# A change to a kernel

A Trainium2 kernel in Tile for eight cores. Each change is traced through the code before it is run; then its result is given, and at the end why.

## The inputs

From the reference program:

~~~python
kernel_name = 'mk_sandwich_d1_jaxref_r8_c51f67'
~~~

The reference program's inputs, by name, type and shape, before any split over the cores:

~~~text
L0_attn_hidden_states: bfloat16 [1, 1024, 256]
L0_attn_q_a_w: bfloat16 [192, 256]
L0_attn_q_a_ln_w: bfloat16 [192]
L0_attn_q_b_w: bfloat16 [3072, 192]
L0_attn_kv_a_w: bfloat16 [1088, 256]
L0_attn_kv_a_ln_w: bfloat16 [64]
L0_attn_kv_b_w: bfloat16 [4096, 64]
L0_attn_o_w: bfloat16 [256, 2048]
L0_attn_sp_q_w: bfloat16 [256, 256]
L0_attn_sp_k_w: bfloat16 [256, 256]
L0_attn_sp_v_w: bfloat16 [256, 256]
L0_attn_sp_o_w: bfloat16 [256, 256]
L0_attn_gate_w: bfloat16 [2, 256]
L0_attn_gate_b: bfloat16 [2]
L0_ffn_up_kernel: bfloat16 [256, 1024]
L0_ffn_up_bias: bfloat16 [1024]
L0_ffn_down_kernel: bfloat16 [1024, 256]
L0_ffn_down_bias: bfloat16 [256]
~~~

## The kernel

This version passes the check below.

~~~python
import numpy as np
import ml_dtypes
from concourse import bass, mybir
BF = mybir.dt.bfloat16
F32 = mybir.dt.float32
I32 = mybir.dt.int32
ACT = mybir.ActivationFunctionType
OP = mybir.AluOpType
AX = mybir.AxisListType
ROWS = ("core_a", "core_b", "hbm")
GROUPS = [list(range(8))]
SC_MAIN = 192.0 ** -0.5
SC_PAT = 0.25
L_MIN, L_MAX = 1e-25, 1e25
def input_shard_spec():
    return {
        "L0_attn_hidden_states": (None, ROWS, None),
        "L0_attn_q_b_w": (ROWS, None),
        "L0_attn_kv_b_w": (ROWS, None),
        "L0_attn_o_w": (None, ROWS),
        "L0_attn_sp_q_w": (ROWS, None),
        "L0_attn_sp_k_w": (ROWS, None),
        "L0_attn_sp_v_w": (ROWS, None),
        "L0_ffn_up_kernel": (None, ROWS),
        "L0_ffn_down_kernel": (ROWS, None),
    }
def _rope_tables():
    inv = 1.0 / 10000.0 ** (np.arange(0, 64, 2, dtype=np.float32) / 64)
    ang = np.outer(inv, np.arange(1024, dtype=np.float32)).astype(np.float32)
    ang = np.tile(ang, (4, 1)).reshape(128, 2, 512)
    sign = np.where(np.arange(128) % 64 < 32, -1.0, 1.0)[:, None, None]
    return np.stack([np.cos(ang), sign * np.sin(ang)], 2).astype(ml_dtypes.bfloat16)
def kernel(tc, ins, outs):
    nc = tc.nc
    rope_d = nc.inline_tensor(_rope_tables(), name="rope_tab")
    pid = nc.sync.partition_id()
    with (
        tc.sbuf_pool(name="sb", bufs=1) as sb,
        tc.sbuf_pool(name="pp", bufs=8) as pp,
        tc.sbuf_pool(name="fb", bufs=2) as fb,
        tc.psum_pool(name="ps", bufs=3) as ps,
        tc.psum_pool(name="pb", bufs=1) as pb,
        tc.psum_pool(name="pa", bufs=1) as pa,
        tc.manual_schedule(),
    ):
        _body(tc, nc, ins, outs[0], rope_d, pid, sb, pp, fb, ps, pb, pa)
def _body(tc, nc, ins, out_d, rope_d, pid, sb, pp, fb, ps, pb, pa):
    def s_tile(shape=(128, 2, 512), dt=F32):
        return ps.tile(list(shape), dt, name="s", tag="s")
    def a_tile(shape, dt):
        return pa.tile(shape, dt, name="a", tag="a")
    def b_tile(shape=(128, 512), dt=F32):
        return pb.tile(list(shape), dt, name="b", tag="b")
    def T(shape, dt, name):
        return sb.tile(shape, dt, name=name)
    qa = ins["L0_attn_q_a_w"]
    kva = ins["L0_attn_kv_a_w"]
    qb = ins["L0_attn_q_b_w"]
    x = T([128, 256], BF, "x")
    w1 = T([128, 256], BF, "w1")
    w2 = T([128, 256], BF, "w2")
    w3 = T([128, 256], BF, "w3")
    w4 = T([128, 256], BF, "w4")
    qbn = T([128, 2, 192], BF, "qbn")
    qbp = T([128, 192], BF, "qbp")
    kvb = T([128, 4, 64], BF, "kvb")
    lnq = T([128, 2], BF, "lnq")
    lnk = T([128, 1], BF, "lnk")
    gb = T([128, 2], BF, "gb")
    rope = T([128, 2, 2, 512], BF, "rope")
    wq = T([128, 512], BF, "wq")
    ow = T([128, 2, 256], BF, "ow")
    spo = T([128, 2, 256], BF, "spo")
    ubias = T([1, 1024], BF, "ubias")
    dbias = T([1, 256], BF, "dbias")
    qln = ins["L0_attn_q_a_ln_w"]
    nc.scalar.preload_act_table_set("abs_reciprocal_sqrt_and_small")
    nc.sync.dma_start(out=x[:], in_=ins["L0_attn_hidden_states"][0, :, :])
    nc.scalar.dma_start(out=w3[34:66, :], in_=ins["L0_attn_sp_q_w"][:, :])
    nc.sync.dma_start(out=w1[:], in_=qa[0:128, :])
    nc.sync.dma_start(out=w2[0:64, :], in_=qa[128:192, :])
    nc.scalar.dma_start(out=w3[66:98, :], in_=ins["L0_attn_sp_k_w"][:, :])
    nc.scalar.dma_start(out=qbn[:], in_=qb[:, :].rearrange("(h r) c -> r h c", h=2)[0:128])
    for hh in range(2):
        nc.sync.dma_start(out=qbp[64 * hh:64 * hh + 64, :], in_=qb[192 * hh + 128:192 * hh + 192, :])
    nc.sync.dma_start(out=gb[:], in_=ins["L0_attn_gate_b"][:].unsqueeze(0).broadcast_to([128, 2]))
    nc.sync.dma_start(out=lnq[:, 0:1], in_=qln[0:128].unsqueeze(1))
    nc.sync.dma_start(out=lnq[0:64, 1:2], in_=qln[128:192].unsqueeze(1))
    kln = ins["L0_attn_kv_a_ln_w"]
    nc.sync.dma_start(out=w4[:], in_=kva[bass.ds(pid * 128 + 64, 128), :])
    nc.sync.dma_start(out=lnk[0:64, :], in_=kln[:].unsqueeze(1))
    nc.sync.dma_start(out=lnk[64:128, :], in_=kln[:].unsqueeze(1))
    nc.sync.dma_start(out=rope[:], in_=rope_d[:, :, :, :])
    idt = T([128, 128], BF, "idt")
    ident = idt[:]
    nc.gpsimd.memset(ident, 0.0)
    nc.gpsimd.affine_select(out=ident, in_=ident, compare_op=OP.not_equal, fill=1.0, base=0,
                            pattern=[[-1, 128]], channel_multiplier=1)
    nc.gpsimd.dma_start(out=w2[64:128, :], in_=kva[0:64, :])
    nc.gpsimd.dma_start(out=w3[2:34, :], in_=ins["L0_attn_sp_v_w"][:, :])
    nc.gpsimd.dma_start(out=w3[0:2, :], in_=ins["L0_attn_gate_w"][:, :])
    nc.gpsimd.dma_start(out=kvb[:], in_=ins["L0_attn_kv_b_w"][:, :].rearrange("(g d) c -> d g c", g=4))
    zt = T([128, 512], BF, "zt")
    nc.vector.memset(zt[:], 0.0)
    def warm(t, k, n=256):
        for _ in range(k):
            nc.tensor.matmul(t, lhsT=zt[:, 0:128], rhs=zt[:, 0:n], start=True, stop=True, skip_group_check=True)
    ones = T([1, 128], BF, "ones")
    eps5 = T([128, 1], F32, "eps5")
    eps6 = T([128, 1], F32, "eps6")
    vown = T([128, 72], BF, "vown")
    PQ = T([128, 1024], BF, "PQ")
    PK = T([128, 1024], BF, "PK")
    wTp = T([128, 2, 256], BF, "wTp")
    pv = T([128, 8, 2, 17], BF, "pv")
    nc.vector.memset(eps5[:], 1e-5)
    nc.vector.memset(eps6[:], 1e-6)
    nc.vector.memset(ones[:], 1.0)
    nc.vector.memset(wTp[:], 0.0)
    wl = T([128, 2, 256], BF, "wl")
    nc.vector.memset(wl[64:128, 1, :], 0.0)
    nc.vector.memset(pv[:, :, :, 16:17], 1.0)
    onesb = T([128, 1], BF, "onesb")
    nc.vector.memset(onesb[:], 1.0)
    nc.vector.memset(vown[:, 64:72], 0.0)
    nc.vector.memset(vown[:, 64:66], 1.0)
    hT_all = T([128, 8, 2, 128], BF, "hT_all")
    hqT_all = T([128, 8, 2, 128], BF, "hqT_all")
    V = T([128, 8, 72], BF, "V")
    K0 = T([128, 8, 128], BF, "K0")
    K1 = T([128, 8, 128], BF, "K1")
    wovd = T([128, 8, 2, 256], BF, "wovd")
    upq_all = T([128, 8, 2, 128], BF, "upq_all")
    dnq_all = T([128, 8, 256], BF, "dnq_all")
    rc0 = T([128, 8, 64], BF, "rc0")
    rc1 = T([128, 8, 64], BF, "rc1")
    rcp = T([128, 8, 32], BF, "rcp")
    fl_all = T([128, 8, 16], BF, "fl_all")
    res_all = T([128, 8, 256], BF, "res_all")
    cc_ctx = tc.collective(replica_groups=GROUPS, shared_outs=[hT_all[:], hqT_all[:], V[:], K0[64:128], K1[0:64],
                           wovd[:], upq_all[:], dnq_all[:], rc0[:], rc1[:], rcp[:], res_all[:], fl_all[:]], sems=14)
    with cc_ctx as cc:
        sems = list(cc.sems)
        def send(dst, src, pat, sem, rearr=False):
            kw = {"rearrange" if rearr else "repeat": pat}
            return cc.remote_dma_broadcast_einops(dst, src, remote_sem=sem, **kw)
        def stats(src, name):
            st = T([128, 6], F32, name + "st")
            mv = T([128, 2], F32, name + "mv")
            rs = T([128, 1], F32, name + "rs")
            nc.vector.bn_stats(out=st[:], in_=src)
            nc.vector.bn_aggr(out=mv[:], in_=st[:])
            nc.scalar.activation(out=rs[:], in_=mv[:, 1:2], func=ACT.Abs_reciprocal_sqrt, bias=eps5[:])
            nc.scalar.preload_act_table_set("natural_log_exp_and_others")
            return mv, rs
        mv, rs = stats(x[:], "l0")
        h = T([128, 256], BF, "h")
        for c in range(2):
            cs = slice(128 * c, 128 * c + 128)
            nc.vector.tensor_scalar(out=h[:, cs], in0=x[:, cs], scalar1=mv[:, 0:1], scalar2=rs[:], op0=OP.subtract, op1=OP.mult)
        wT = T([128, 2, 354], BF, "wT")
        tw = b_tile((128, 2, 512), BF)
        dz = s_tile()
        m1 = s_tile()
        warm(dz[:, 0, :], 6, 512)
        for c in range(2):
            nc.tensor.transpose(tw[:, c, 0:128], w1[:, 128 * c:128 * c + 128], ident)
        hT = T([128, 2, 128], BF, "hT")
        ht_ps = a_tile([128, 128], BF)
        nc.tensor.transpose(ht_ps[:], h[:, 0:128], ident)
        nc.tensor.matmul(dz[:, 1, 0:128], lhsT=h[:, 128:256], rhs=ident, start=True, stop=True)
        nc.vector.tensor_copy(hT[:, 0, :], ht_ps[:])
        nc.vector.tensor_copy(hT[:, 1, :], dz[:, 1, 0:128])
        tw3 = a_tile([128, 2, 98], BF)
        for c in range(2):
            nc.tensor.transpose(tw3[:, c, :], w3[0:98, 128 * c:128 * c + 128], ident[0:98, 0:98])
        for c in range(2):
            nc.tensor.transpose(tw[:, c, 128:256], w2[:, 128 * c:128 * c + 128], ident)
        i0 = [send(hT_all[:, :, c, :], hT[:, c, :], "R p n -> S p R n", sems[12 * c]) for c in range(2)]
        nc.scalar.copy(wT[:, :, 256:290], tw3[:, :, 0:34])
        wv = wTp[:].rearrange("p c (k r h d) -> p c k r h d", k=2, r=2, h=2)
        for k in range(2):
            for r in range(2):
                nc.scalar.copy(wv[:, :, k, r, :, 0:16], tw3[:, :, 34 + 32 * k:66 + 32 * k].rearrange("p c (h d) -> p c h d", h=2))
        nc.vector.tensor_copy(wT[:, :, 0:256], tw[:, :, 0:256])
        nat = a_tile([128, 512], F32)
        warm(dz[:, 0, :], 1, 512)
        warm(dz[:, 0, 0:256], 1)
        for c in range(2):
            nc.tensor.matmul(nat[:, 0:258], lhsT=hT[:, c, :], rhs=wT[:, c, 0:258], start=(c == 0), stop=(c == 1))
        for c, n in ((0, 128), (1, 64)):
            cs = slice(128 * c, 128 * c + n)
            for col, wd, l, r in ((0, 64, qbp[:, cs], ident[:, 0:64]), (64, 64, qbn[:, 0, cs], kvb[:, 0, :]),
                                  (128, 64, qbn[:, 1, cs], kvb[:, 2, :]), (192, 64, qbp[:, cs], ident[:, 64:128])):
                nc.tensor.matmul(m1[0:n, c, col:col + wd], lhsT=l, rhs=r, start=(col == 0), stop=True, skip_group_check=True)
        mw = T([128, 2, 256], BF, "mw")
        nc.vector.memset(mw[64:128, 1, :], 0.0)
        nc.vector.tensor_copy(mw[:, 0, :], m1[:, 0, 0:256])
        nc.vector.tensor_copy(mw[0:64, 1, :], m1[0:64, 1, 0:256])
        ss = T([128, 2], F32, "ss")
        junk = T([128, 192], BF, "junk")
        rr = T([128, 2], F32, "rr")
        gt = T([128, 6], F32, "gt")
        nc.scalar.activation(out=junk[:], in_=nat[:, 0:192], func=ACT.Square, scale=192.0 ** -0.5, accum_out=ss[:, 0:1])
        nc.scalar.activation(out=junk[:, 0:64], in_=nat[:, 192:256], func=ACT.Square, scale=0.125, accum_out=ss[:, 1:2])
        nc.scalar.activation(out=rr[:], in_=ss[:], func=ACT.Ln, bias=eps6[:])
        nc.scalar.activation(out=rr[:], in_=rr[:], func=ACT.Exp, scale=-0.5)
        nc.vector.tensor_tensor(out=gt[:, 0:2], in0=nat[:, 256:258], in1=gb[:], op=OP.add)
        nc.vector.tensor_tensor(out=gt[:, 2:3], in0=gt[:, 1:2], in1=gt[:, 0:1], op=OP.subtract)
        nc.vector.tensor_tensor(out=gt[:, 3:4], in0=gt[:, 0:1], in1=gt[:, 1:2], op=OP.subtract)
        def proj(dst, wtile, cols, src, g):
            for c in range(2):
                nc.tensor.matmul(dst, lhsT=wtile[:, c, cols], rhs=src[:, 4 * g:4 * g + 4, c, :], start=(c == 0), stop=(c == 1))
        def half(g):
            return slice(512 * g, 512 * g + 512)
        pqt = s_tile()[:, 0, :]
        pkt = s_tile()[:, 0, :]
        for c in range(2):
            cc.wait_inc(sems[12 * c], i0[c], acquire=[hT_all[:, :, c, :]])
            for q, t in enumerate((pqt, pkt)):
                nc.tensor.matmul(t, lhsT=wTp[:, c, 128 * q:128 * q + 128], rhs=hT_all[:, 0:4, c, :], start=(c == 0), stop=(c == 1))
        nc.scalar.copy(PQ[:, half(0)], pqt)
        nc.scalar.activation(out=gt[:, 2:4], in_=gt[:, 2:4], func=ACT.Exp)
        hq = T([128, 256], BF, "hq")
        hqT = T([128, 2, 128], BF, "hqT")
        cT = T([128, 128], BF, "cT")
        cdup = T([128, 2, 64], BF, "cdup")
        nc.vector.tensor_copy(PK[:, 0:256], pkt[:, 0:256])
        nc.vector.tensor_copy(PK[:, 256:512], pkt[:, 256:512])
        nc.vector.tensor_scalar(out=hq[:], in0=h[:], scalar1=rr[:, 0:1], scalar2=None, op0=OP.mult)
        nc.vector.tensor_scalar(out=cdup[:], in0=nat[:, 192:256].unsqueeze(1).broadcast_to([128, 2, 64]), scalar1=rr[:, 1:2],
                                scalar2=None, op0=OP.mult)
        wk = T([128, 2, 128], BF, "wk")
        Wq = T([128, 2, 256], BF, "Wq")
        nc.gpsimd.tensor_tensor(out=wl[:, 0, :], in0=w1[:], in1=lnq[:, 0:1].broadcast_to([128, 256]), op=OP.mult)
        nc.gpsimd.tensor_tensor(out=wl[0:64, 1, :], in0=w2[0:64, :], in1=lnq[0:64, 1:2].broadcast_to([64, 256]), op=OP.mult)
        Q0 = T([128, 1024], BF, "Q0")
        Q1 = T([128, 1024], BF, "Q1")
        owT = T([128, 2, 256], BF, "owT")
        spoT = T([128, 2, 256], BF, "spoT")
        G = T([128, 8, 2], F32, "G")
        ctx = T([128, 2, 8, 64], BF, "ctx")
        ctp = T([128, 8, 32], BF, "ctp")
        RA = {}
        def bg_wk():
            wkt = a_tile([128, 2, 128], BF)
            for c in range(2):
                nc.tensor.transpose(wkt[:, c, :], w4[:, 128 * c:128 * c + 128], ident)
            nc.vector.tensor_copy(wk[:], wkt[:])
        def bg_hq():
            hqct = a_tile([128, 3, 128], BF)
            for c in range(2):
                nc.tensor.transpose(hqct[:, c, :], hq[:, 128 * c:128 * c + 128], ident)
            nc.tensor.transpose(hqct[:, 2, :], cdup[:].rearrange("p a b -> p (a b)"), ident)
            nc.vector.tensor_copy(hqT[:], hqct[:, 0:2, :])
            RA["i1"] = send(hqT_all[:], hqT[:], "R p c n -> S p R c n", sems[1])
            nc.vector.tensor_scalar(out=cT[:], in0=hqct[:, 2, :], scalar1=lnk[:], scalar2=None, op0=OP.mult)
            i = send(K0[64:128], cT[64:128, :], "R p n -> S p R n", sems[1])
            i += send(K1[0:64], cT[0:64, :], "R p n -> S p R n", sems[1])
            RA["i1"] += i
        def bg_pk1():
            t = s_tile()
            proj(t[:, 0, :], wTp, slice(128, 256), hT_all, 1)
            RA["pk1"] = t
        def ev_pk1():
            nc.vector.tensor_copy(PK[:, half(1)], RA["pk1"][:, 0, :])
        def bg_m2():
            m2 = b_tile((128, 2, 256), F32)
            for f in range(2):
                for c in range(2):
                    nc.tensor.matmul(m2[:, f, :], lhsT=wl[:, c, 128 * f:128 * f + 128], rhs=mw[:, c, :], start=(f == 0 and c == 0),
                                     stop=(c == 1), skip_group_check=True)
            RA["m2"] = m2
        def ev_m2():
            nc.vector.tensor_copy(Wq[:], RA["m2"][:])
        def bg_pq1():
            t = b_tile()
            proj(t[:], wTp, slice(0, 128), hT_all, 1)
            nc.vector.tensor_copy(PQ[:, half(1)], t[:])
        def bg_pv():
            pvt = a_tile([128, 8, 2, 16], F32)
            for r in range(8):
                for c in range(2):
                    nc.tensor.matmul(pvt[:, r], lhsT=hT_all[:, r, c, :], rhs=wT[:, c, 258:290], start=(r == 0 and c == 0),
                                     stop=(c == 1), skip_group_check=True)
            nc.vector.tensor_copy(pv[:, :, :, 0:16], pvt[:])
        def rot_load(dst, src, p0, n):
            for a in range(p0, p0 + n, 64):
                nc.sync.dma_start(out=dst[a:a + 32, :], in_=src[a + 32:a + 64, :])
                (nc.gpsimd if n > 64 else nc.sync).dma_start(out=dst[a + 32:a + 64, :], in_=src[a:a + 32, :])
        def bg_k(g):
            t = b_tile()
            proj(t[:], wk, slice(0, 128), hT_all, g)
            ra, rb = RA["k", g] = T([128, 512], BF, f"rak{g}"), T([128, 512], BF, f"rbk{g}")
            nc.vector.tensor_copy(ra[:], t[:])
            rot_load(rb, ra, 0, 128)
        def fin_k(g, part):
            ra, rb = RA["k", g]
            if part == 0:
                nc.gpsimd.tensor_tensor(out=ra[:], in0=ra[:], in1=rope[:, g, 0, :], op=OP.mult)
                nc.gpsimd.tensor_tensor(out=rb[:], in0=rb[:], in1=rope[:, g, 1, :], op=OP.mult)
                return
            for b, K in enumerate((K0, K1)):
                rs_ = slice(64 * b, 64 * b + 64)
                nc.vector.tensor_tensor(out=K[rs_, 4 * g:4 * g + 4, :].rearrange("p a b -> p (a b)"), in0=ra[rs_, :], in1=rb[rs_, :],
                                        op=OP.add)
        QB = (Q0, Q1)
        def bg_q(g, j):
            t = b_tile()
            proj(t[:], Wq, slice(128 * j, 128 * j + 128), hqT_all, g)
            if j == 0:
                RA["q", g] = T([128, 512], BF, f"rbq{g}")
            nc.vector.tensor_copy(QB[j][:, half(g)], t[:])
            rot_load(RA["q", g], QB[j][:, half(g)], 64 * j, 64)
        def fin_q(g, part):
            rb = RA["q", g]
            eng = nc.gpsimd if part else nc.vector
            Q = QB[part]
            rs_ = slice(64 * part, 64 * part + 64)
            eng.tensor_tensor(out=rb[rs_, :], in0=rb[rs_, :], in1=rope[rs_, g, 1, :], op=OP.mult)
            eng.tensor_tensor(out=Q[rs_, half(g)], in0=Q[rs_, half(g)], in1=rope[rs_, g, 0, :], op=OP.mult)
            eng.tensor_tensor(out=Q[rs_, half(g)], in0=Q[rs_, half(g)], in1=rb[rs_, :], op=OP.add)
        def bg_gate0():
            nc.vector.tensor_copy(vown[:, 0:64], cdup[:, 0, :])
        xc = T([128, 256], F32, "xc")
        vxe = T([128, 1], F32, "vxe")
        def bg_gate2():
            nc.gpsimd.tensor_scalar(out=vxe[:], in0=mv[:, 1:2], scalar1=1e-5, scalar2=None, op0=OP.add)
            nc.gpsimd.tensor_scalar(out=xc[:], in0=x[:], scalar1=mv[:, 0:1], scalar2=None, op0=OP.subtract)
            nc.vector.tensor_scalar(out=gt[:, 2:4], in0=gt[:, 2:4], scalar1=1.0, scalar2=None, op0=OP.add)
            nc.vector.reciprocal(gt[:, 0:2], gt[:, 2:4])
            nc.vector.tensor_copy(vown[:, 66:68], gt[:, 0:2])
            nc.vector.tensor_tensor(out=vown[:, 68:70], in0=gt[:, 0:2], in1=vown[:, 66:68], op=OP.subtract)
        def bg_bgloads():
            nc.sync.dma_start(out=wq[:, 0:256].rearrange("p (c n) -> p c n", c=2),
                              in_=ins["L0_ffn_up_kernel"][:, :].rearrange("(c p) n -> p c n", p=128))
            nc.sync.dma_start(out=wq[:, 256:512], in_=ins["L0_ffn_down_kernel"][:, :])
            nc.sync.dma_start(out=ow[:], in_=ins["L0_attn_o_w"][:, :].rearrange("(c p) n -> p c n", p=128))
            nc.sync.dma_start(out=spo[:], in_=ins["L0_attn_sp_o_w"][:, :].rearrange("(c p) n -> p c n", p=128))
            nc.sync.dma_start(out=ubias[:], in_=ins["L0_ffn_up_bias"][:].unsqueeze(0))
            nc.sync.dma_start(out=dbias[:], in_=ins["L0_ffn_down_bias"][:].unsqueeze(0))
        def bg_owT(src, dst):
            t = a_tile([128, 2, 256], BF)
            for c in range(2):
                for d in range(2):
                    nc.tensor.transpose(t[:, d, 128 * c:128 * c + 128], src[:, c, 128 * d:128 * d + 128], ident)
            nc.vector.tensor_copy(dst[:], t[:])
        wov = T([128, 2, 256], BF, "wov")
        wsum = T([128, 2, 2], F32, "wsum")
        def centre(w, k):
            p = nc.gpsimd if k else nc.vector
            nc.vector.tensor_reduce(out=wsum[:, k, :], in_=w[:], axis=AX.X, op=OP.add)
            p.tensor_scalar(out=wsum[:, k, :], in0=wsum[:, k, :], scalar1=1.0 / 256, scalar2=None, op0=OP.mult)
            for d in range(2):
                p.tensor_scalar(out=w[:, d, :], in0=w[:, d, :], scalar1=wsum[:, k, d:d + 1], scalar2=None, op0=OP.subtract)
        def bg_wov():
            t = b_tile((128, 2, 256), F32)
            for hd in range(2):
                for d in range(2):
                    nc.tensor.matmul(t[64 * d:64 * d + 64, hd, :], lhsT=kvb[:, 2 * hd + 1, :], rhs=owT[:, hd, :],
                                     start=(hd == 0), stop=True, skip_group_check=True)
            nc.vector.tensor_scalar(out=wov[:], in0=t[:], scalar1=lnk[:], scalar2=None, op0=OP.mult)
        wt = T([128, 16, 32], BF, "wt")
        am = T([128, 16], F32, "am")
        iv = T([128, 16], F32, "iv")
        xq = T([128, 16, 32], F32, "xq")
        c2 = T([128, 16, 32], F32, "c2")
        c4 = T([128, 16, 32], F32, "c4")
        wqq = T([128, 512], BF, "wqq")
        dbs = T([1, 1], F32, "dbs")
        def bg_quant():
            v = p = nc.vector
            yield v.transpose(wt[:].rearrange("p a b -> p (a b)"), wq[:])
            yield v.tensor_reduce(out=am[:], in_=wt[:], axis=AX.X, op=OP.max, apply_absolute_value=True)
            v.tensor_scalar(out=am[:], in0=am[:], scalar1=1e-30, scalar2=None, op0=OP.max)
            v.tensor_scalar(out=am[:].bitcast(I32), in0=am[:].bitcast(I32), scalar1=0x7F800000, scalar2=None, op0=OP.bitwise_and)
            v.reciprocal(iv[:], am[:])
            v.tensor_scalar(out=iv[:], in0=iv[:], scalar1=4.0 * (1.0 + 2.0 ** -10), scalar2=None, op0=OP.mult)
            yield v.tensor_scalar(out=am[:], in0=am[:], scalar1=0.25, scalar2=None, op0=OP.mult)
            yield p.tensor_tensor(out=xq[:], in0=wt[:], in1=iv[:].unsqueeze(2).broadcast_to([128, 16, 32]), op=OP.mult)
            yield v.tensor_scalar(out=xq[:], in0=xq[:], scalar1=6.0, scalar2=-6.0, op0=OP.min, op1=OP.max)
            yield v.tensor_scalar(out=c2[:].bitcast(I32), in0=xq[:].bitcast(I32), scalar1=0x7F800000, scalar2=None, op0=OP.bitwise_and)
            yield v.tensor_scalar(out=c2[:], in0=c2[:], scalar1=1.0, scalar2=None, op0=OP.max)
            yield v.scalar_tensor_tensor(out=c4[:], in0=c2[:], scalar=1.5 * 2.0 ** 22, in1=xq[:], op0=OP.mult, op1=OP.add)
            yield v.scalar_tensor_tensor(out=xq[:], in0=c2[:], scalar=-1.5 * 2.0 ** 22, in1=c4[:], op0=OP.mult, op1=OP.add)
            yield v.tensor_tensor(out=wt[:], in0=xq[:], in1=am[:].unsqueeze(2).broadcast_to([128, 16, 32]), op=OP.mult)
            v.transpose(wqq[:], wt[:].rearrange("p a b -> p (a b)"))
            dq = wqq[:, 256:512]
            v.tensor_reduce(out=am[:, 0:1], in_=dq, axis=AX.X, op=OP.add)
            v.tensor_scalar(out=am[:, 0:1], in0=am[:, 0:1], scalar1=1.0 / 256, scalar2=None, op0=OP.mult)
            yield v.tensor_scalar(out=dq, in0=dq, scalar1=am[:, 0:1], scalar2=None, op0=OP.subtract)
        def bg_dbias():
            nc.vector.tensor_reduce(out=dbs[:], in_=dbias[:], axis=AX.X, op=OP.add)
            nc.gpsimd.tensor_scalar(out=dbs[:], in0=dbs[:], scalar1=1.0 / 256, scalar2=None, op0=OP.mult)
            nc.gpsimd.tensor_scalar(out=dbias[:], in0=dbias[:], scalar1=dbs[:], scalar2=None, op0=OP.subtract)
        def post(at, sfx, hooks=()):
            v = nc.vector
            v1, rs1, rs2, cv, t1 = (T([128, 1], F32, n + sfx) for n in ("v1", "rs1", "rs2", "cv", "t1"))
            jk = T([128, 256], BF, "jk" + sfx)
            jq = T([128, 256], BF, "jq" + sfx)
            y1 = T([128, 256], F32, "y1" + sfx)
            nc.scalar.activation(out=jq[:], in_=at, func=ACT.Square, scale=1.0 / 16, accum_out=v1[:])
            v.scalar_tensor_tensor(out=jk[:], in0=at, scalar=2.0 / 256, in1=xc[:], op0=OP.mult, op1=OP.mult, accum_out=cv[:])
            nc.scalar.activation(out=rs1[:], in_=v1[:], func=ACT.Abs_reciprocal_sqrt, bias=eps5[:])
            v.tensor_scalar(out=t1[:], in0=v1[:], scalar1=rs1[:], scalar2=cv[:], op0=OP.mult, op1=OP.add)
            nc.scalar.activation(out=rs2[:], in_=t1[:], func=ACT.Abs_reciprocal_sqrt, scale=rs1[:], bias=vxe[:])
            nc.scalar.preload_act_table_set("gelu_apprx_tanh_and_others")
            h2 = T([128, 256], BF, "h2" + sfx)
            h2T = T([128, 2, 128], BF, "h2T" + sfx)
            dg = T([128, 128], BF, "dg" + sfx)
            for f in hooks[0:1]:
                f(None)
            v.scalar_tensor_tensor(out=h2[:], in0=at, scalar=rs1[:], in1=xc[:], op0=OP.mult, op1=OP.add)
            v.tensor_scalar(out=dg[:], in0=ident, scalar1=rs2[:], scalar2=None, op0=OP.mult)
            v.scalar_tensor_tensor(out=y1[:], in0=at, scalar=rs1[:], in1=x[:], op0=OP.mult, op1=OP.add)
            FS = ((0, 2), (2, 4), (4, 6), (6, 8))
            ups = [s_tile((128, 4, 128)), s_tile((128, 4, 128)), s_tile((128, 8, 128))]
            warm(b_tile()[:], 4, 512)
            bt = b_tile((128, 4, 128))
            ups.append(bt[:, 2:4, :])
            for (f0, f1), up in zip(FS, ups):
                for f in range(f0, f1):
                    nc.tensor.matmul(up[:, f - f0, :], lhsT=ubias[:, 128 * f:128 * f + 128], rhs=ones[:], start=(f == f0),
                                     stop=False, skip_group_check=True)
            h2_ps = (bt[:, 0, :], ups[2][:, 4, :])
            dn = a_tile([128, 512], F32)
            dno = dn[:, 0:256]
            for f in hooks[1:2]:
                f(ups[2][0:1, 6, 0:1])
            for c in range(2):
                nc.tensor.matmul(h2_ps[c], lhsT=h2[:, 128 * c:128 * c + 128], rhs=dg[:], start=(c == 1), stop=True, skip_group_check=True)
            nc.tensor.matmul(dno, lhsT=ones[:], rhs=dbias[:], start=True, stop=False)
            for c in range(2):
                v.tensor_copy(h2T[:, c, :], h2_ps[c])
            for f in hooks[2:]:
                f(ups[2][0:1, 6, 0:1])
            gT = T([128, 8, 128], BF, "gT" + sfx)
            for (f0, f1), up, order in zip(FS, ups, ("a0 a1 a2 b0 b1", "a3 b2 b3", "a4 a5 b4 b5", "a6 a7 b6 b7")):
                for o in order.split():
                    f, c = int(o[1]), int(o[0] == "b")
                    k = next(k for k, (u0, u1) in enumerate(FS) if u0 <= f < u1)
                    nc.tensor.matmul(ups[k][:, f - FS[k][0], :], lhsT=upq_all[:, f, c, :], rhs=h2T[:, c, :], start=False,
                                     stop=(c == 1), skip_group_check=True)
                nc.scalar.activation(out=gT[:, f0:f1, :], in_=up[:, 0:f1 - f0, :], func=ACT.Gelu_apprx_tanh)
            nc.scalar.preload_act_table_set("abs_reciprocal_sqrt_and_small")
            for f in range(8):
                nc.tensor.matmul(dno, lhsT=gT[:, f, :], rhs=dnq_all[:, f, :], start=False, stop=(f == 7))
            st3, mv3, rs3 = (T([128, k], F32, n + sfx) for k, n in ((6, "st3"), (2, "mv3"), (1, "rs3")))
            res = T([128, 256], BF, "res" + sfx)
            v.bn_stats(out=st3[:], in_=dno)
            v.bn_aggr(out=mv3[:], in_=st3[:])
            nc.scalar.activation(out=rs3[:], in_=mv3[:, 1:2], func=ACT.Abs_reciprocal_sqrt, bias=eps5[:])
            v.scalar_tensor_tensor(out=res[:], in0=dno, scalar=rs3[:], in1=y1[:], op0=OP.mult, op1=OP.add)
            return res
        K0f = K0[:].rearrange("p a b -> p (a b)")
        K1f = K1[:].rearrange("p a b -> p (a b)")
        P = lambda g: [("p", g, b, kp) for kp in range(4) for b in range(2)]
        M = lambda g, b: [("m", g, b, kp) for kp in range(4)]
        steps = P(0) + P(1) + M(0, 0) + M(1, 0) + M(0, 1) + M(1, 1)
        accs = {}
        used = set()
        def s_mm(sts):
            ts = [s_tile() for _ in sts]
            for t, (kind, g, b, kp) in zip(ts, sts):
                for j in range(2):
                    kk, qq = ((K0f, Q0[:]), (K1f, Q1[:]))[b] if kind == "m" else (PK[:], PQ[:])
                    rg = slice(0, 128) if kind == "m" else slice(64 * j + 32 * b, 64 * j + 32 * b + 32)
                    kt = 2 * kp + j
                    nc.tensor.matmul(t[:, j, :], lhsT=kk[rg, 128 * kt:128 * kt + 128], rhs=qq[rg, half(g)], start=True, stop=True)
            ps_ = []
            for t, st in zip(ts, sts):
                p = pp.tile([128, 2, 512], BF, name="p", tag="p")
                for qs in (slice(0, 384), slice(384, 512)) if st == steps[-1] else (slice(0, 512),):
                    nc.scalar.activation(out=p[:, :, qs], in_=t[:, :, qs], func=ACT.Exp, scale=(SC_PAT if st[0] == "p" else SC_MAIN))
                ps_.append(p)
            return ps_
        def acc_of(kind, g, b, qt):
            key = ("p",) if kind == "p" else (g, b, qt // 3 if g and b else 0)
            if key not in accs:
                accs[key] = b_tile() if kind == "m" and (g == 0 or key[2]) else a_tile([128, 512], F32)
            return key, accs[key]
        def pv_mm(st, p):
            kind, g, b, kp = st
            for qts in ((0, 1, 2), (3,)) if st == steps[-1] else ((0, 1, 2, 3),):
                for j in range(2):
                    kt = 2 * kp + j
                    for qt in qts:
                        key, acc = acc_of(kind, g, b, qt)
                        if kind == "m":
                            o = acc[:, 65 * qt:65 * qt + 65]
                            v = V[:, kt, 0:65]
                        else:
                            o = acc[:, 136 * b + 68 * g + 17 * qt:136 * b + 68 * g + 17 * qt + 17]
                            v = pv[:, kt, b, :]
                        nc.tensor.matmul(o, lhsT=p[:, j, 128 * qt:128 * qt + 128], rhs=v, start=(key not in used),
                                         stop=(kt == 7), skip_group_check=True)
                        used.add(key)
        RL = T([128, 6, 8], F32, "RL")
        rlg = T([128, 6, 8], F32, "rlg")
        nc.vector.memset(RL[:, 0:4, 4:8], 1.0)
        def fin_p():
            a = accs[("p",)][:, 0:272].rearrange("p (b q c) -> p b q c", b=2, c=17)
            rl, rg = (t[:, 4:6, :] for t in (RL, rlg))
            nc.vector.reciprocal(rl, a[:, :, :, 16])
            nc.vector.tensor_tensor(out=rg, in0=rl, in1=G[:, :, 1].unsqueeze(1).broadcast_to([128, 2, 8]), op=OP.mult)
            nc.vector.tensor_tensor(out=ctp[:].rearrange("p q (b c) -> p b q c", b=2), in0=a[:, :, :, 0:16],
                                    in1=rg.unsqueeze(3).broadcast_to([128, 2, 8, 16]), op=OP.mult)
        def fin_m(g, b):
            parts = []
            for h, q0, q1 in ((0, 0, 3), (1, 3, 4)) if g and b else ((0, 0, 4),):
                a = accs[(g, b, h)][:, 65 * q0:65 * q1].rearrange("p (q c) -> p q c", c=65)
                parts.append((a, RL[:, 2 * g + b, q0:q1], rlg[:, 2 * g + b, q0:q1], slice(4 * g + q0, 4 * g + q1), q1 - q0))
            for a, rl, rg, q, n in parts:
                nc.vector.reciprocal(rl, a[:, :, 64])
            for a, rl, rg, q, n in parts:
                nc.vector.tensor_tensor(out=rg, in0=rl, in1=G[:, q, 0], op=OP.mult)
            for a, rl, rg, q, n in parts:
                nc.vector.tensor_tensor(out=ctx[:, b, q, :], in0=a[:, :, 0:64], in1=rg.unsqueeze(2).broadcast_to([128, n, 64]), op=OP.mult)
        qz = bg_quant()
        def quant(n):
            for _ in range(n):
                next(qz, None)
        fl = T([128, 4], F32, "fl")
        flb = T([128, 16], BF, "flb")
        fcol = T([128, 1], BF, "fcol")
        flag = T([1, 1], I32, "flag")
        def flag_send():
            v = nc.vector
            r = RL[:].rearrange("p a b -> p (a b)")
            v.tensor_reduce(out=fl[:, 0:1], in_=r, axis=AX.X, op=OP.max)
            v.tensor_reduce(out=fl[:, 1:2], in_=r, axis=AX.X, op=OP.min)
            v.tensor_scalar(out=fl[:, 0:1], in0=fl[:, 0:1], scalar1=1.0 / L_MIN, scalar2=None, op0=OP.is_le)
            v.scalar_tensor_tensor(out=fl[:, 2:3], in0=fl[:, 1:2], scalar=1.0 / L_MAX, in1=fl[:, 0:1], op0=OP.is_ge, op1=OP.mult)
            v.tensor_scalar(out=flb[:], in0=fl[:, 2:3].broadcast_to([128, 16]), scalar1=-1.0, scalar2=1.0, op0=OP.mult, op1=OP.add)
            i = send(fl_all[:], flb[:], "R p n -> S p R n", sems[10])
            cc.wait_inc(sems[10], i, acquire=[fl_all[:]])
        def flag_reduce(t):
            nc.vector.tensor_reduce(out=fcol[:], in_=fl_all[:, :, 0], axis=AX.X, op=OP.max)
        def flag_sum(t):
            nc.tensor.matmul(t, lhsT=fcol[:], rhs=onesb[:], start=True, stop=True, skip_group_check=True)
        def flag_copy(t):
            nc.vector.tensor_copy(flag[:], t)
        t3 = {}
        def pair_copy():
            w = wovd[64:128].rearrange("p (i a) b n -> p i a b n", a=2)
            nc.gpsimd.tensor_copy(w[:, :, 0], w[:, :, 1])
        cxT = T([128, 10, 128], BF, "cxT")
        def tr4(src, n, k):
            t = s_tile((128, 4, 128), BF)
            for j in range(n):
                nc.tensor.transpose(t[:, j, :], src(j), ident)
            return t
        W = {}
        def ev_p0():
            cc.wait_inc(sems[1], RA["i1"], acquire=[hqT_all[:], K0[64:128], K1[0:64]])
        def ev_v():
            W["i3"] = send(V[:], vown[:], "R p n -> S p R n", sems[3])
        def ev_vw():
            cc.wait_inc(sems[3], W["i3"], acquire=[V[:]])
        def ev_G():
            nc.vector.tensor_tensor(out=G[:], in0=V[:, :, 66:68], in1=V[:, :, 68:70], op=OP.add)
        def ev_wov():
            W["iw"] = send(wovd[:], wov[:], "R p b n -> S p R b n", sems[4])
        def ev_quant():
            i = send(upq_all[:], wqq[:, 0:256].rearrange("p (c n) -> p c n", c=2), "R p c n -> S p R c n", sems[5])
            i += send(dnq_all[:], wqq[:, 256:512], "R p n -> S p R n", sems[5])
            cc.wait_inc(sems[5], i, acquire=[upq_all[:], dnq_all[:]])
        def ev_ctp():
            i = send(rcp[:], ctp[:], "R p S f -> S p R f", sems[6], True)
            cc.wait_inc(sems[6], i, acquire=[rcp[:]])
        def ev_c0():
            i = W["iw"] + send(rc0[:], ctx[:, 0], "R p S f -> S p R f", sems[4], True)
            cc.wait_inc(sems[4], i, acquire=[wovd[:], rc0[:]])
        def tr_p():
            t = tr4(lambda j: rcp[:, 4 * j:4 * j + 4, :].rearrange("p a b -> p (a b)"), 2, 0)
            nc.vector.tensor_copy(cxT[:, 8:10, :], t[:, 0:2, :])
        def tr_0():
            t = tr4(lambda j: rc0[:, 2 * j:2 * j + 2, :].rearrange("p a b -> p (a b)"), 4, 0)
            nc.vector.tensor_copy(cxT[:, 0:4, :], t[:])
        L = lambda f, *a: (lambda: f(*a))
        bg = {
            0: [bg_pk1, bg_hq, bg_m2, ev_m2, ev_pk1, bg_gate0, bg_bgloads, ev_p0],
            2: [bg_wk, bg_pq1],
            4: [bg_pv, L(bg_k, 0)],
            5: [L(quant, 1)],
            6: [L(bg_k, 1)],
            7: [L(quant, 1)],
            8: [L(bg_q, 0, 0), L(fin_k, 0, 0)],
            9: [bg_gate2, ev_v, L(quant, 1)],
            10: [L(bg_q, 1, 0), L(fin_k, 1, 0)],
            11: [L(fin_k, 0, 1)],
            12: [L(bg_q, 0, 1), L(fin_q, 0, 0)],
            13: [L(fin_k, 1, 1)],
            14: [L(bg_q, 1, 1), ev_vw, ev_G],
            15: [L(fin_q, 1, 0), L(fin_q, 0, 1)],
            17: [L(quant, 1)],
            18: [ev_ctp],
            19: [L(quant, 1)],
            20: [L(bg_owT, ow, owT), L(centre, owT, 0), L(fin_q, 1, 1), L(quant, 1)],
            22: [L(quant, 1)],
            23: [],
            24: [bg_wov, ev_wov, bg_dbias],
            25: [ev_c0, L(quant, 1)],
            26: [L(quant, 1)],
            27: [L(bg_owT, spo, spoT), pair_copy, L(centre, spoT, 1)],
            28: [L(quant, 1)],
            29: [L(quant, 1)],
            30: [L(quant, 9)],
        }
        after_pv = {
            15: [fin_p],
            19: [lambda: fin_m(0, 0)],
            23: [lambda: fin_m(1, 0)],
            27: [lambda: fin_m(0, 1)],
            31: [lambda: fin_m(1, 1)],
        }
        pend = []
        def pop():
            m, a, b = pend.pop(0)
            pv_mm(a, b)
            for f in after_pv.get(m, ()):
                f()
        n = 0
        while n < len(steps):
            m, lag = (2, {4: 6, 6: 5}.get(n, 4)) if steps[n][0] == "p" else (1, 3 if n >= 30 else 2)
            pend += [(n + k, steps[n + k], p) for k, p in enumerate(s_mm(steps[n:n + m]))]
            for k in range(n, n + m):
                for _ in range(min(2, len(pend) - lag - (n + m - 1 - k))):
                    pop()
                for f in bg.get(k, ()):
                    f()
            n += m
        while pend:
            pop()
        i = send(rc1[:], ctx[:, 1], "R p S f -> S p R f", sems[8], True)
        nc.scalar.preload_act_table_set("abs_reciprocal_sqrt_and_small")
        att = a_tile([128, 512], F32)
        at = att[:, 0:256]
        tr_p()
        tr_0()
        warm(s_tile()[:, 0, :], 3, 512)
        for r in range(2):
            nc.tensor.matmul(at, lhsT=cxT[:, 8 + r, :], rhs=spoT[:, r, :], start=(r == 0), stop=False)
        for r in range(4):
            nc.tensor.matmul(at, lhsT=cxT[:, r, :], rhs=wovd[:, 2 * r, 0, :], start=False, stop=False)
        cc.wait_inc(sems[8], i, acquire=[rc1[:]])
        flag_send()
        ev_quant()
        ts = [s_tile((128, 128), BF), s_tile((128, 128), BF), s_tile((128, 128), BF), b_tile((128, 128), BF)]
        for r, t in enumerate(ts):
            nc.tensor.transpose(t[:], rc1[:, 2 * r:2 * r + 2, :].rearrange("p a b -> p (a b)"), ident)
        for r, t in enumerate(ts):
            (nc.scalar.copy if r == 2 else nc.vector.tensor_copy)(cxT[:, 4 + r, :], t[:])
        for r in range(4):
            nc.tensor.matmul(at, lhsT=cxT[:, 4 + r, :], rhs=wovd[:, 2 * r, 1, :], start=False, stop=(r == 3))
        res = post(at, "", (flag_reduce, flag_sum, flag_copy))
        rr_ = [slice(a, b) for a, b in ((0, 16), (16, 48), (48, 80), (80, 112), (112, 128))]
        sk = [sems[k] for k in (9, 11, 13, 2, 7)]
        i = [send(res_all[rows], res[rows, :], "R p n -> S p R n", sk[k]) for k, rows in enumerate(rr_)]
        for k, rows in enumerate(rr_):
            cc.wait_inc(sk[k], i[k], acquire=[res_all[rows]])
            (nc.sync if k % 2 else nc.scalar).dma_start(out=out_d[0, :, :].rearrange("(r p) d -> p r d", p=128)[rows], in_=res_all[rows])
    bad = nc.values_load(flag[0:1, 0:1], min_val=0, max_val=1024)
    with tc.If(bad > 0):
        for hd in range(4):
            b, pat = hd % 2, hd >= 2
            kk, qq = (PK[32 * b:32 * b + 32], PQ[32 * b:32 * b + 32]) if pat else ((K0f, Q0[:]), (K1f, Q1[:]))[b]
            sc = SC_PAT if pat else SC_MAIN
            w = 17 if pat else 65
            for qt in range(8):
                nm_ = f"{hd}{qt}"
                t = s_tile()
                for j in range(2):
                    nc.tensor.matmul(t[:, j, :], lhsT=qq[:, 128 * qt:128 * qt + 128], rhs=kk[:, 512 * j:512 * j + 512], start=True, stop=True)
                mx = fb.tile([128, 2], F32, name="mx", tag="mx")
                nc.vector.tensor_reduce(out=mx[:, 0:1], in_=t[:], axis=AX.XY, op=OP.max)
                nc.vector.tensor_scalar(out=mx[:, 1:2], in0=mx[:, 0:1], scalar1=-sc, scalar2=None, op0=OP.mult)
                p = fb.tile([128, 1024], BF, name="fp", tag="fp")
                nc.scalar.activation(out=p[:].rearrange("p (a b) -> p a b", a=2), in_=t[:], func=ACT.Exp, bias=mx[:, 1:2], scale=sc)
                tp = b_tile((128, 8, 128), BF)
                for kt in range(8):
                    nc.tensor.transpose(tp[:, kt, :], p[:, 128 * kt:128 * kt + 128], ident)
                pT = fb.tile([128, 8, 128], BF, name="fpT", tag="fpT")
                nc.vector.tensor_copy(pT[:], tp[:])
                o = a_tile([128, 512], F32)
                for kt in range(8):
                    nc.tensor.matmul(o[:, 0:w], lhsT=pT[:, kt, :], rhs=pv[:, kt, b, :] if pat else V[:, kt, 0:65],
                                     start=(kt == 0), stop=(kt == 7))
                rl = fb.tile([128, 2], F32, name="frl", tag="frl")
                nc.vector.reciprocal(rl[:, 0:1], o[:, w - 1:w])
                nc.vector.tensor_tensor(out=rl[:, 1:2], in0=rl[:, 0:1], in1=G[:, qt, 1 if pat else 0:2 if pat else 1], op=OP.mult)
                dst = ctp[:, qt, 16 * b:16 * b + 16] if pat else ctx[:, b, qt, :]
                nc.vector.tensor_scalar(out=dst, in0=o[:, 0:w - 1], scalar1=rl[:, 1:2], scalar2=None, op0=OP.mult)
        with tc.collective(replica_groups=GROUPS, shared_outs=[rc0[:], rc1[:], rcp[:], res_all[:]], sems=2) as cc:
            sems = list(cc.sems)
            i = send(rcp[:], ctp[:], "R p S f -> S p R f", sems[0], True)
            i += send(rc0[:], ctx[:, 0], "R p S f -> S p R f", sems[0], True)
            i += send(rc1[:], ctx[:, 1], "R p S f -> S p R f", sems[0], True)
            cc.wait_inc(sems[0], i, acquire=[rcp[:], rc0[:], rc1[:]])
            for src, n, c0, k in ((rcp, 2, 8, 4), (rc0, 4, 0, 2), (rc1, 4, 4, 2)):
                t = tr4(lambda j: src[:, k * j:k * j + k, :].rearrange("p a b -> p (a b)"), n, 0)
                nc.vector.tensor_copy(cxT[:, c0:c0 + n, :], t[:, 0:n, :])
            nc.scalar.preload_act_table_set("abs_reciprocal_sqrt_and_small")
            att = a_tile([128, 512], F32)
            at = att[:, 0:256]
            for r in range(10):
                rhs = spoT[:, r - 8, :] if r >= 8 else wovd[:, 2 * (r % 4), r // 4, :]
                nc.tensor.matmul(at, lhsT=cxT[:, r, :], rhs=rhs, start=(r == 0), stop=(r == 9))
            res = post(at, "f")
            i = send(res_all[:], res[:], "R p n -> S p R n", sems[1])
            cc.wait_inc(sems[1], i, acquire=[res_all[:]])
        nc.sync.dma_start(out=out_d[0, :, :].rearrange("(r p) d -> p r d", p=128), in_=res_all[:])
~~~

## The check

Each version is built for the chip and then run in the instruction-level simulator with its race detector on. The run must end, and the outputs must be finite and agree with the reference within bounds. A version can fail by a data race, a semaphore race, a deadlock, NaN or inf, wrong values, a read of memory that it has not written, or a refusal by the build. The simulator fills memory that was never written with NaN and refuses most reads of bytes that still belong to an earlier tile. Tile gives a tile its slot at its first write; tiles of one tag take their slots in the order in which the code first writes them, while other ready work may be reordered; a deadlock over slots is found when the kernel is built. The race detector takes semaphore waits and drains, with what follows from them, as order. Queue order serves between TensorE's matmuls and transposes, except in the row-tile case below; on another engine it does not order a compute instruction's write after an earlier compute instruction's read, whatever the distance. It also counts as data races, when nothing orders them, two engines on one PSUM bank and 32-partition quadrant, reads included; two matmuls from different row tiles of one tiling mode into one bank and quadrant; and two Pool instructions in which different Q7 cores both read or both write the same 16 partitions, the cores being counted from each operand's start partition. A wait on an engine's compute instruction covers its earlier compute instructions. Most reads of SBUF or PSUM bytes last written under another tensor's name are refused, padding included.

## Change 1, to the kernel above

~~~diff
--- before.py
+++ after.py
@@ -81,8 +81,7 @@
     nc.sync.dma_start(out=w2[0:64, :], in_=qa[128:192, :])
     nc.scalar.dma_start(out=w3[66:98, :], in_=ins["L0_attn_sp_k_w"][:, :])
     nc.scalar.dma_start(out=qbn[:], in_=qb[:, :].rearrange("(h r) c -> r h c", h=2)[0:128])
-    for hh in range(2):
-        nc.sync.dma_start(out=qbp[64 * hh:64 * hh + 64, :], in_=qb[192 * hh + 128:192 * hh + 192, :])
+    nc.sync.dma_start(out=qbp[:].rearrange("(h r) c -> h r c", h=2), in_=qb[:, :].rearrange("(h r) c -> h r c", h=2)[:, 128:192, :])
     nc.sync.dma_start(out=gb[:], in_=ins["L0_attn_gate_b"][:].unsqueeze(0).broadcast_to([128, 2]))
     nc.sync.dma_start(out=lnq[:, 0:1], in_=qln[0:128].unsqueeze(1))
     nc.sync.dma_start(out=lnq[0:64, 1:2], in_=qln[128:192].unsqueeze(1))
~~~

### Trace

1. The diff has one hunk. The two-trip loop of `nc.sync.dma_start` into `qbp[64*hh:64*hh+64, :]` becomes one sync DMA. Its destination is `qbp[:].rearrange("(h r) c -> h r c", h=2)`, and its source is `qb` viewed as `h r c` and cut at `[:, 128:192, :]`. It touches SBUF tile `qbp` [128,192] BF only. PSUM, pool tags and explicit semaphores are untouched.

2. Source, by numbers. `qbn` takes `[0:128]` of the same per-head rows and the old loop read rows `192*hh+128` to `192*hh+192`, so there are 384 rows, 192 per head. For h=0 the new slice covers rows 128..191; for h=1 it covers 320..383. The old trips read 128:192 and 320:384, so the source rows agree. The element step is 1 and each row is 192 elements, 384 bytes.

3. Destination shapes. Both sides are [2, 64, 192], so element counts match: 24576 each. No dtype cast occurs, both being bf16, so the SP queue is legal in that respect.

4. Destination as an access pattern. One row of `qbp` is 192 elements. The view has steps [64 rows, 2], [1 row, 64], [1, 192]. Dim 0 is `h`, with two entries, at partitions 0 and 64. The second dim, `r`, steps one whole partition. The question is whether that second dim can move to another partition.

5. The Trainium skill's DMA page answers this in its rules for kernel authors: an SBUF-side pattern whose non-leading dim steps whole partitions builds and runs but mis-addresses, because the DGE takes the partition from dim 0 only and applies later steps inside that partition's row. The exemption is for a destination walked through a DGE shape register; nothing on the printed line asks for one.

6. Could the two outer dims fold into one? On the destination alone, 64 rows × 2 and 1 row × 64 make one run of 128 rows. The source cannot fold the same way: from h=0, row 191, to h=1, row 320, is a jump of 129 rows. A fold would therefore leave the two sides with different shapes. Whether the builder re-splits the copy into something legal is not shown in the printed lines, so this possibility stays open.

7. Trips under the dim-0 reading. At h=0, r=0, partition 0 bytes 0..383 of `qbp` are written correctly. At r=1 the data goes to partition 0 bytes 384..767, past the row's end and into the next tensor. At r=32 it starts at byte 12288, and at r=63 it ends at byte 24576. For h=1 the same happens from partition 64. Thus only partitions 0 and 64 of `qbp` receive their data; partitions 1..63 and 65..127 receive nothing. An engine check on that overrun would be an out-of-bounds access.

8. Who reads `qbp`? The `m1` loop uses `lhsT=qbp[:, cs]` with `r=ident[:, 0:64]` and `ident[:, 64:128]`, for `cs` 0:128 and 128:192. All 128 partitions are read. No other printed line writes `qbp`: there is no memset, and the two former DMAs were its sole writers. A read of 126 never-written partitions follows on the TensorE, ahead of the copies into `mw`.

9. Do the other DMAs here hide the same form and show it tolerated? `qbn` uses `"(h r) c -> r h c"` on the DRAM side, with `qbn[:]` in partition-first order. `kvb`, `wq`, `ow` and `spo` also rearrange the DRAM side or split the free dim only. The sends keep `p` on dim 0 of SBUF. Hence no passing line uses a partition step in a later dim of SBUF.

10. Ordering. Tile derives the wait of the `m1` matmuls from the accesses to `qbp`, so one DMA in place of two leaves the dependence covered. The stray 24 KB could also collide with loads or memsets of neighbouring tiles, since nothing tracks those bytes under the neighbour's name. That depends on the layout and timing, whereas step 8 does not.

11. Weighing. Source, dtype and dependence are sound. The destination names partitions in its second dim, which the DGE applies within a partition. The expected first failure is an out-of-row access or the read of unwritten `qbp` rows by the `m1` matmuls. A refusal at build is less likely, as the skill says the form builds. A pass would need the pattern to be taken flat or to be split by the builder.

Verdict before the run: it reads memory that it has not written, or goes out of bounds (chance of passing: 36 in 100).

### Result

The version read memory that it had not written, or went out of bounds.

~~~text
concourse.bass_interp.WorkerFailure: Worker process crashed during simulation: 1 (exit code 1), 2 (exit code 1), 3 (exit code 1), 4 (exit code 1), 5 (exit code 1), 6 (exit code 1), 7 (exit code 1), 8 (exit code 1)
Worker 1 raised ValueError: qbp_122: access pattern [[12288, 2], [1, 12288]] at element offset 0, with 2-byte elements, spans bytes [0, 24576) of each partition, counted from the tensor's first byte there, but the tensor's bytes there are [0, 384). On trn2 a run past the end does not wrap into the next partition: it lands on whatever is allocated after the tensor in the same one. Keep the access inside the tensor, or allocate one tensor that covers the whole range
(The other workers' errors are in this exception's `raised`, and on stderr.)
~~~

## Trying a fix

Step 7 found this fault: the message's pattern on `qbp_122` puts 2 entries of `h` on partitions and 12288 = 64 × 192 elements, or 24576 bytes, in each 384-byte row. Only dim 0 may step partitions, so one way to keep the single load is for `r` to lead and `h` to move into the free dimension.

~~~diff
--- before.py
+++ after.py
@@ -63,5 +63,5 @@
     w4 = T([128, 256], BF, "w4")
     qbn = T([128, 2, 192], BF, "qbn")
-    qbp = T([128, 192], BF, "qbp")
+    qbp = T([64, 2, 192], BF, "qbp")
     kvb = T([128, 4, 64], BF, "kvb")
     lnq = T([128, 2], BF, "lnq")
@@ -82,5 +82,5 @@
     nc.scalar.dma_start(out=w3[66:98, :], in_=ins["L0_attn_sp_k_w"][:, :])
     nc.scalar.dma_start(out=qbn[:], in_=qb[:, :].rearrange("(h r) c -> r h c", h=2)[0:128])
-    nc.sync.dma_start(out=qbp[:].rearrange("(h r) c -> h r c", h=2), in_=qb[:, :].rearrange("(h r) c -> h r c", h=2)[:, 128:192, :])
+    nc.sync.dma_start(out=qbp[:], in_=qb[:, :].rearrange("(h r) c -> r h c", h=2)[128:192])
     nc.sync.dma_start(out=gb[:], in_=ins["L0_attn_gate_b"][:].unsqueeze(0).broadcast_to([128, 2]))
     nc.sync.dma_start(out=lnq[:, 0:1], in_=qln[0:128].unsqueeze(1))
@@ -190,6 +190,6 @@
         for c, n in ((0, 128), (1, 64)):
             cs = slice(128 * c, 128 * c + n)
-            for col, wd, l, r in ((0, 64, qbp[:, cs], ident[:, 0:64]), (64, 64, qbn[:, 0, cs], kvb[:, 0, :]),
-                                  (128, 64, qbn[:, 1, cs], kvb[:, 2, :]), (192, 64, qbp[:, cs], ident[:, 64:128])):
+            for col, wd, l, r in ((0, 64, qbp[:, 0, cs], ident[0:64, 0:64]), (64, 64, qbn[:, 0, cs], kvb[:, 0, :]),
+                                  (128, 64, qbn[:, 1, cs], kvb[:, 2, :]), (192, 64, qbp[:, 1, cs], ident[0:64, 0:64])):
                 nc.tensor.matmul(m1[0:n, c, col:col + wd], lhsT=l, rhs=r, start=(col == 0), stop=True, skip_group_check=True)
         mw = T([128, 2, 256], BF, "mw")
~~~

The single DMA now has the form of the passing `qbn` load: `r` on 64 partitions, then `h`, then 192 columns. Each `m1` copy contracts 64 rows with a 64 × 64 identity and yields the same values. The tile grows by 384 bytes per partition. The risk is 64-row and 128-row matmuls sharing a bank, but the passing bias matmuls already mix one row with 128 there, so it weighs little. Chance of passing: 92 in 100.

The patched version passed the check.

The run confirms that one DMA with `r` leading is accepted and that the outputs stay within bounds; the version was not run on a chip. The patch cures the fault and keeps the single load. It gives up the 128-partition layout of `qbp` for 64 partitions and 384 more bytes on each. "Only dim 0 may step partitions" leaves out the shape-register exemption of step 5. No printed line needs the same mending.

## Why change 1 failed

A DMA takes the SBUF partition from dim 0 only and applies later steps inside that partition's row; the Trainium skill's DMA page states this rule. Before the change each of the two loads had its 64 partitions in dim 0. The simulator refused the access itself, before any matmul read `qbp`.

The change would go wrong on a chip as well: the skill page records, measured on trn2, that such a DMA builds and runs but puts the data in unrelated SBUF bytes.

The trace in hindsight. The forecast was right. Steps 4, 5 and 7 decided it, and they hold. Step 6 left open whether the builder would re-split the copy; the printed pattern settles that it kept `h` as dim 0 and merged `r` with `c`. Step 11 named two candidates, the out-of-row access or the later read of unwritten rows; the first is what was met. The collision with neighbouring tiles in step 10 was never reached.

To carry over. When several DMAs into SBUF are merged through a rearranged tile view, check that the SBUF side's partitions all lie in dim 0; unless a destination is walked through a DGE shape register, a later dim that steps whole partitions runs along one partition's row and past its end.
